# A change to a kernel

A Trainium2 kernel in raw Bass. Each change is traced through the code before it is run; then its result is given, and at the end why.

## The inputs

From the reference program:

~~~python
kernel_name = 'mk_adaln_ffn_d2_seqx_r8_9b0f8c'
~~~

The reference program's inputs, by name, type and shape:

~~~text
x: float32 [64, 32, 512]
cond_128: float32 [64, 128]
fside_S_0: float32 [32]
L0_cond_W0: float32 [128, 128]
L0_cond_b0: float32 [128]
L0_cond_W1: float32 [128, 128]
L0_cond_b1: float32 [128]
L0_cond_W2: float32 [128, 8]
L0_cond_b2: float32 [8]
L0_cond_weight: float32 [8, 32, 32, 1]
L0_cond_bias_k: float32 [8, 32]
L0_ffn_gate_w: int32 [512, 1792]
L0_ffn_gate_z: int32 [4, 1792]
L0_ffn_gate_s: float32 [4, 1792]
L0_ffn_up_w: int32 [512, 1792]
L0_ffn_up_z: int32 [4, 1792]
L0_ffn_up_s: float32 [4, 1792]
L0_ffn_down_w: int32 [1792, 512]
L0_ffn_down_z: int32 [14, 512]
L0_ffn_down_s: float32 [14, 512]
L1_cond_weight: float32 [32, 8, 9]
L1_cond_c_weight: float32 [32, 128]
L1_ffn_gate: float32 [8, 16]
L1_ffn_kernel: float32 [512, 512]
L1_ffn_bias: float32 [512]
L1_ffn_lora_A: float32 [16, 32, 512]
L1_ffn_lora_B: float32 [16, 512, 32]
L1_ffn_lora_A_shared: float32 [32, 512]
L1_ffn_lora_B_shared: float32 [512, 32]
~~~

## The kernel

This version passes the check below. Parts that the changes do not touch are left out, as marked.

~~~python
from contextlib import ExitStack
import concourse.bass as bass
from concourse import mybir
F32 = mybir.dt.float32
F32R = mybir.dt.float32r
I32 = mybir.dt.int32
ALU = mybir.AluOpType
ACT = mybir.ActivationFunctionType
AX = mybir.AxisListType
P = 128
B, S, H = 64, 32, 512
I = 1792
G = H // P
IT = I // P
TOK = 512
TB = B * S // TOK
BB = TOK // S
UNITS = TB * IT
PH = 4
C = H // P
KX = 8
NL, R = 16, 32
GB = 8
QB = 4
NQ = B // QB
BANKS = 8
# ... lines 27 to 35 stand in the diff
def spans(widths):
    at, out = 0, {}
    for name, w in widths.items():
        out[name] = (at, at + w)
        at += w
# ... lines 41 to 46 stand in the diff
        out.append((tile, engine))
    def zero(it, kind):
        add("act" if kind == 2 else "dve", "zero", it, kind)
    start_codes = [(it, kind) for it in range(AHEAD) for kind in range(3)]
    def codes(n):
        for _ in range(min(n, len(start_codes))):
            zero(*start_codes.pop(0))
    add("act", "hid", 0)
    add("act", "hid", 1)
    add("act", "logit")
    add("dve", "ctx")
    codes(2)
    add("dve", "att")
    codes(4)
    add("act", "agg", 0)
    codes(3)
    for c in range(G):
# ... lines 64 to 70 stand in the diff
            if u < UNITS:
                add("act" if g == 0 else "dve", "gate", u, g)
                if g == 2 and tb + 1 < TB and MIX_AT < it <= MIX_AT + G:
                    add("dve", "mix", tb + 1, it - MIX_AT - 1)
                if g == 1 and prep:
                    zero(u + AHEAD, 0)
                add("act" if g == 0 else "dve", "up", u, g)
                if g in (1, 2) and prep:
                    zero(u + AHEAD, g)
            if u >= LAG:
# ... lines 81 to 106 stand in the diff
    turns = {"act": 0, "dve": 0}
    freed_at = []
    for _, engine in ring:
        turns[engine] += 1
        freed_at.append((engine, turns[engine]))
    with ExitStack() as ctx:
        def sb(name, shape, dt=F32):
            return ctx.enter_context(nc.sbuf_tensor(name, shape, dt))
        def sem(name):
            return ctx.enter_context(nc.semaphore(name))
        psum = ctx.enter_context(nc.psum_tensor("psum", [P, BANKS, 512], F32))
        wgu = sb("wgu", [P, IT * 2 * G * P], F32R)
# ... lines 119 to 124 left out
        blocks = sb("blocks", [P, BB // 4, P])
        load = sb("load", [P, 5120])
        agg = sb("agg", [P, TB * 4, S])
        abr = sb("abr", [64, TOK], F32R)
        convw = sb("convw", [P, 2, 3 * P], F32R)
        kc = sb("kc", [P, KEEP_W])
        onesr = sb("onesr", [64, P], F32R)
        identr = sb("identr", [P, P], F32R)
        ones = sb("ones", [1, B])
        attrep = sb("attrep", [P, 2, B])
        att_t = sb("att_t", [KX, B])
        ctxb = sb("ctxb", [P, B])
        soft = sb("soft", [B, 4 + KX])
        silu_warm = sb("silu_warm", [1, 1])
        def kept(name, rows=P):
            a, b = KEEP_AT[name]
            return kc[0:rows, a:b]
# ... lines 142 to 146 left out
        ident = kept("ident")
        acc_f = acc[:, :, :, :].rearrange("p a b t -> p (a b t)")
        def first(name, rows=P):
            a, b = START_AT[name]
            return acc_f[0:rows, a:b]
        att_wide = acc_f[0:B, 1024:1280]
        zeros_i = acc_f[0:3 * IT, 1280:1792].bitcast(I32)
        def abf(tb):
            return acc_f[0:KX, 1280:1792] if tb == 0 else load[0:KX, 4096:4608]
        hid_t = acc_f[:, 1792:1920].rearrange("p (n b) -> p n b", n=2)
        zeros_r = wgu_v[0:3 * IT, IT - 1, 1, :, :].rearrange("p g i -> p (g i)")
        stage = load[:, 0:2048].rearrange("p (s n) -> p s n", s=SLOTS)
        xrow = load[:, 2048:4096].rearrange("p (t h) -> p t h", t=4)
        chooser = load[:, 4096:5120].rearrange("p (k n) -> p k n", k=2)
# ... lines 161 to 174 stand in the diff
        start_in, keep_in, zeros_in, conv_in = sem("start_in"), sem("keep_in"), sem("zeros_in"), sem("conv_in")
        codes_in = [sem(f"codes_in{s}") for s in range(SLOTS)]
        rows_in = sem("rows_in")
        resid_in = [sem(f"resid_in{t}") for t in range(TB)]
        k_in, la_in, lb_in, shb_in = sem("k_in"), sem("la_in"), sem("lb_in"), sem("shb_in")
        stored = [sem(f"stored{i}") for i in range(3)]
        filled = sem("filled")
        freed = {"act": sem("freed_act"), "dve": sem("freed_dve")}
        memsets = sem("memsets")
        zeros_ready = sem("zeros_ready")
        down_float = sem("down_float")
        warm = sem("warm")
        negmax_ready, exp_ready = sem("negmax_ready"), sem("exp_ready")
        dve_chain = sem("dve_chain")
        att_ready = sem("att_ready")
# ... lines 190 to 192 left out
        conv_hi, conv_lo = sem("conv_hi"), sem("conv_lo")
        mix_hi = sem("mix_hi")
        blocks_ready = sem("blocks_ready")
        silu_done, prod_done, hid_hi, hid_lo = sem("silu_done"), sem("prod_done"), sem("hid_hi"), sem("hid_lo")
        added = sem("added")
        k_hi, k_lo = sem("k_hi"), sem("k_lo")
        pads = sem("pads")
        ax_pads = sem("ax_pads")
        turn_hi, back_hi, la_hi, lb_hi, ax_hi = (sem("turn_hi"), sem("back_hi"), sem("la_hi"),
                                                 sem("lb_hi"), sem("ax_hi"))
        sh_hi, sh_lo = sem("sh_hi"), sem("sh_lo")
        gsel_ready = sem("gsel_ready")
        def bank(*tile):
            return psum[:, place[tile] % BANKS, :]
        def is_filled(eng, *tile):
            eng.wait_ge(filled, place[tile] + 1)
        def is_freed(eng, *tile):
            engine, count = freed_at[place[tile]]
            eng.wait_ge(freed[engine], count)
        def choose(eng, tb):
            if tb:
                is_filled(eng, "agg", tb - 1)
            for k in range(2):
                a = attrep[:, k, tb * BB:(tb + 1) * BB].unsqueeze(2).to_broadcast([P, BB, S])
                d = kept("delta").unsqueeze(1).to_broadcast([P, BB, S])
                last = eng.tensor_tensor(chooser[:, k, :].rearrange("p (b i) -> p b i", b=BB), a, d, ALU.mult)
            last.then_inc(chooser_ready, 1)
        def bias(eng, tb):
            if tb == 1:
                is_filled(eng, "agg", TB - 1)
            if tb > 1:
                eng.wait_ge(ab_lo, tb)
            a = att_t[:, tb * BB:(tb + 1) * BB].unsqueeze(2).to_broadcast([KX, BB, S])
            b = kept("bk", KX).unsqueeze(1).to_broadcast([KX, BB, S])
            eng.tensor_tensor(abf(tb).rearrange("k (b o) -> k b o", b=BB), a, b, ALU.mult)\
               .then_inc(abf_ready, 1)
        def bias_lo(eng, tb):
# ... lines 230 to 235 stand in the diff
            def load_codes(it):
                for n in range(3 * it, 3 * it + 3):
                    if n >= SLOTS:
                        last_it, last_kind = divmod(n - SLOTS, 3)
                        if last_kind == 2:
                            sp.wait_ge(down_float, last_it + 1)
                        else:
                            is_freed(sp, "zero", last_it, last_kind)
                    sp.dma_start(stage[:, n % SLOTS, :].bitcast(I32), codes[n]).then_inc(codes_in[n % SLOTS], 16)
            def load_rows(tb):
                if tb:
                    sp.wait_ge(filled, place[("mix", tb - 1, G - 1)] + 1)
                sp.dma_start(xrow, x_rows[tb]).then_inc(rows_in, 16)
            sp.dma_start(acc_f[:, 0:START_W], start).then_inc(start_in, 16)
            sp.dma_start(kc[:, :], keep).then_inc(keep_in, 16)
# ... lines 251 to 253 left out
            sp.dma_start(conv_f, conv).then_inc(conv_in, 16)
            for it in range(2, IT):
                load_codes(it)
                if it == 4:
                    sp.dma_start(resid[:, 0:BB, :, :], x_phase[:, 0:BB]).then_inc(resid_in[0], 16)
                if it == 9:
                    load_rows(1)
            for tb in range(1, TB):
                sp.dma_start(resid[:, tb * BB:(tb + 1) * BB, :, :],
                             x_phase[:, tb * BB:(tb + 1) * BB]).then_inc(resid_in[tb], 16)
            for tb in range(2, TB):
                load_rows(tb)
# ... lines 266 to 273 stand in the diff
                is_freed(sp, "lin", tb, c)
                sp.dma_start(out[tb, c], staged[:, n % 3, :]).then_inc(stored[n % 3], 16)
            for s in range(3):
                sp.wait_ge(stored[s], 16 * len(range(s, TB * C, 3)))
        @block.tensor
        def _(pe):
            def claim(*tile):
                n = place[tile]
                if n >= BANKS:
                    engine, count = freed_at[n - BANKS]
                    pe.wait_ge(freed[engine], count)
# ... lines 285 to 294 left out
            def aggregate(tb):
                t = claim("agg", tb)
                pe.wait_ge(chooser_ready, tb + 1)
                for n in range(4):
                    for k in range(2):
                        last = pe.matmul(t[:, n * S:(n + 1) * S], chooser[:, k, n * P:(n + 1) * P],
                                         kept("wmix").rearrange("p (k o) -> p k o", k=2)[:, k, :],
                                         start=(k == 0), stop=(k == 1))
                last.then_inc(filled, 1)
            def mix(tb, c):
# ... lines 305 to 312 left out
                for n in range(4):
                    last = pe.matmul(t[:, n * P:(n + 1) * P], xrow[:, n, c * P:(c + 1) * P],
                                     blocks[:, n, :], start=False, stop=(n == 3))
                last.then_inc(filled, 1)
            def project(u, kind, g):
# ... lines 318 to 323 left out
                for half in range(2):
                    last = pe.matmul(t, wgu_v[:, it, kind, g, :], mixed_v[:, tb % 2, half, g, :],
                                     start=(half == 0), stop=(half == 1))
                last.then_inc(filled, 1)
            def down(u, c):
                it = u % IT
                t = claim("down", u, c)
                if c == 0:
                    pe.wait_ge(hid_lo, u + 1)
                    if u < IT:
                        is_freed(pe, "zero", it, 2)
                for half in range(2):
                    last = pe.matmul(t, wd_v[:, it, c, :], hid[:, u % HBUF, half, :],
                                     start=(half == 0), stop=(half == 1))
                last.then_inc(filled, 1)
            def turn(q):
                t = claim("turn", q)
                tb = q * QB // BB
                pe.wait_ge(added, (tb + 1) * IT * C)
                for j in range(QB):
                    last = pe.transpose(t[:, j * P:(j + 1) * P],
                                        resid[:, q * QB + j, :, :].rearrange("p k o -> p (k o)"), ident)
                last.then_inc(filled, 1)
            def convolve(q):
                t = claim("conv", q)
                if q == 0:
                    pe.wait_ge(conv_lo, 1)
                is_freed(pe, "turn", q)
                n = 0
                for j in range(3):
                    for w, x in ((0, 0), (0, 1), (1, 0)):
                        last = pe.matmul(t, convw[:, w, j * P:(j + 1) * P], cin[:, q % 2, x, :, j:j + P],
                                         start=(n == 0), stop=(n == 8))
                        n += 1
                last.then_inc(filled, 1)
            def turn_back(q):
                t = claim("back", q)
                is_freed(pe, "conv", q)
                for j in range(QB):
                    last = pe.transpose(t[:, j * P:(j + 1) * P], cout[:, q % 2, j, :], ident)
                last.then_inc(filled, 1)
            def gate_a(k):
                t = claim("lora_a", k)
                if k == 0:
# ... lines 368 to 374 stand in the diff
                t = claim("lora_b", half)
# ... lines 376 to 382 stand in the diff
            def lora_down(tb):
                t = claim("ax", tb)
                is_freed(pe, "back", 4 * tb + 3)
                if tb == 0:
                    is_freed(pe, "lora_a", PH - 1)
                    pe.wait_ge(sh_lo, 1)
                n = 0
                for k in range(PH):
                    for w, x in THREE:
                        last = pe.matmul(t[0:96, :], ar[:, w, k, tb, :], lin_in[:, tb % 2, x, :, k, :],
                                         start=(n == 0), stop=(n == 11))
                        n += 1
                last.then_inc(filled, 1)
            def linear(tb, c):
                t = claim("lin", tb, c)
                if tb == 0 and c == 0:
                    pe.wait_ge(k_lo, 1)
# ... lines 400 to 409 left out
                for n, (w, x) in enumerate(THREE):
                    last = pe.matmul(t, br[:, w, tb, c, :], axr[:, tb % 2, x, :], start=False, stop=(n == 2))
                last.then_inc(filled, 1)
            for (kind, *at), _ in ring:
# ... lines 414 to 421 left out
                elif kind == "logit":
# ... lines 423 to 426 left out
                    pe.matmul(t, ones[:, :], first("b2", 1), start=False, stop=True).then_inc(filled, 1)
# ... lines 428 to 467 left out
        def _(act):
# ... lines 469 to 472 left out
            def bias_hi(tb):
                act.wait_ge(abf_ready, tb + 1)
                act.wait_ge(memsets, 4)
                if tb:
                    act.wait_ge(filled, place[("mix", tb - 1, G - 1)] + 1)
                act.activation(abr[0:KX, :], abf(tb), ACT.Copy).then_inc(ab_hi, 1)
            def mixed_hi(tb, c):
                is_filled(act, "mix", tb, c)
                act.activation(mixed_v[:, tb % 2, 0, c, :], bank("mix", tb, c), ACT.Copy).then_inc(mix_hi, 1)
# ... lines 482 to 485 left out
            def first_group(u, kind):
                name = ("gate", "up")[kind]
                is_filled(act, name, u, 0)
                if u >= 2:
                    act.wait_ge(hid_lo, u - 1)
                act.activation(acc[:, u % 2, kind, :], bank(name, u, 0), ACT.Copy,
                               scale=sgu[:, u % IT, kind, 0:1]).then_inc(freed["act"], 1)
            def product_hi(u):
                act.wait_ge(prod_done, u + 1)
                act.activation(hid[:, u % HBUF, 0, :], acc[:, u % 2, 1, :], ACT.Copy).then_inc(hid_hi, 1)
            def scale_down(u, c):
                n = u * C + c
                is_filled(act, "down", u, c)
                if n >= 3:
                    act.wait_ge(added, n - 2)
                act.activation(part[:, n % 3, :], bank("down", u, c), ACT.Copy,
                               scale=sd[:, c, u % IT:u % IT + 1]).then_inc(freed["act"], 1)
            def down_to_float(it):
                n = 3 * it + 2
                act.wait_ge(codes_in[n % SLOTS], 16 * (n // SLOTS + 1))
                act.activation(wd_v[:, it, :, :].rearrange("p a b -> p (a b)"),
                               stage[:, n % SLOTS, :].bitcast(I32), ACT.Copy).then_inc(down_float, 1)
            def keep_down(it):
                is_filled(act, "zero", it, 2)
                act.activation(wd_v[:, it, :, :].rearrange("p a b -> p (a b)"), bank("zero", it, 2),
                               ACT.Copy).then_inc(freed["act"], 1)
            def keep_blocks(tb):
                is_filled(act, "agg", tb)
                if tb == 1:
                    act.wait_ge(conv_lo, 1)
                act.activation(agg[:, 4 * tb:4 * tb + 4, :],
                               bank("agg", tb)[:, 0:4 * S].rearrange("p (n o) -> p n o", n=4), ACT.Copy)\
                   .then_inc(freed["act"], 1)
            def place_blocks(tb):
                is_freed(act, "agg", tb)
                if tb:
                    act.wait_ge(filled, place[("mix", tb - 1, G - 1)] + 1)
                for j in range(4):
# ... lines 524 to 529 stand in the diff
                    act.activation(hid_t[:, at[0], :], bank("hid", at[0])[:, 0:B], ACT.Gelu,
                                   bias=first(("b0", "b1")[at[0]])).then_inc(freed["act"], 1)
                elif kind == "logit":
                    act.wait_ge(warm, 1)
                    act.activation(soft[0:1, 3:4], ones[0:1, 0:1], ACT.Exp).then_inc(warm, 1)
                    act.wait_ge(negmax_ready, 1)
                    act.activation(soft[:, 4:4 + KX], bank("logit")[0:B, 0:KX], ACT.Exp, bias=soft[:, 1:2],
                                   accum_out=soft[:, 2:3]).then_inc(freed["act"], 1)
                    act.activation(silu_warm[:, :], ones[0:1, 0:1], ACT.Silu)
# ... lines 539 to 550 left out
            act.activation(convw[:, 0, :], conv_f, ACT.Copy).then_inc(conv_hi, 1)
            for u in range(UNITS + 1):
# ... lines 553 to 566 left out
                    keep_blocks(AGG_AT.index(u) + 1)
                if tb + 1 < TB and MIX_AT < it <= MIX_AT + G:
                    mixed_hi(tb + 1, it - MIX_AT - 1)
                for c in range(1, C):
                    if c == 2 and u + AHEAD < IT:
                        keep_down(u + AHEAD)
                    if u >= LAG:
                        scale_down(u - LAG, c)
                if tb + 1 < TB and it == MIX_AT:
# ... lines 576 to 633 stand in the diff
            pool.memset(onesr[:, :].bitcast(F32), 1.0).then_inc(memsets, 1)
            pool.memset(abr[:, :].bitcast(F32), 0.0).then_inc(memsets, 1)
            pool.memset(blocks[:, :, :], 0.0).then_inc(memsets, 1)
            is_freed(pool, "att")
            pool.wait_ge(keep_in, 16)
            for (kind, *at), _ in ring:
                if kind == "agg" and at[0] + 1 < TB:
                    choose(pool, at[0] + 1)
                elif kind == "gate" and at[1] == 0:
                    tb, it = divmod(at[0], IT)
                    if tb + 1 < TB and it == MIX_AT - 2:
                        pool.wait_ge(added, (at[0] - LAG) * C)
                        bias(pool, tb + 1)
                        pool.wait_ge(abf_ready, tb + 2)
                    if tb + 1 < TB and it == MIX_AT:
                        pool.wait_ge(added, (at[0] - LAG) * C)
                        bias_lo(pool, tb + 1)
                        pool.wait_ge(ab_lo, tb + 2)
                elif kind == "down":
# ... lines 653 to 655 left out
                        pool.wait_ge(resid_in[tb], 16)
                    is_freed(pool, "down", u, c)
                    if u:
                        pool.wait_ge(added, (u - 1) * C + c + 1)
                    slot = (u * C + c) % 3
                    r = resid[:, tb * BB:(tb + 1) * BB, c, :]
                    pool.tensor_tensor(r, r, part[:, slot, :].rearrange("p (b o) -> p b o", b=BB),
                                       ALU.add).then_inc(added, 1)
            pool.wait_ge(added, UNITS * C)
# ... lines 665 to 670 stand in the diff
            def chain(ins):
                steps[0] += 1
                ins.then_inc(dve_chain, 1)
                dve.wait_ge(dve_chain, steps[0])
            def split_codes(it, kind):
                is_filled(dve, "zero", it, kind)
                n = 3 * it + kind
                dve.wait_ge(codes_in[n % SLOTS], 16 * (n // SLOTS + 1))
                if it == IT - 1 and kind == 1:
                    is_filled(dve, "zero", IT - 1, 2)
                dve.tensor_tensor(wgu_v[:, it, kind, :, :].rearrange("p a b -> p (a b)"),
                                  stage[:, n % SLOTS, :].bitcast(I32),
                                  bank("zero", it, kind), ALU.add).then_inc(freed["dve"], 1)
            def mixed_lo(tb, c):
                dve.wait_ge(mix_hi, tb * G + c + 1)
                dve.tensor_tensor(mixed_v[:, tb % 2, 1, c, :], bank("mix", tb, c),
                                  mixed_v[:, tb % 2, 0, c, :], ALU.subtract).then_inc(freed["dve"], 1)
            def add_group(u, kind, g):
                name = ("gate", "up")[kind]
                is_filled(dve, name, u, g)
                is_freed(dve, name, u, g - 1)
                a = acc[:, u % 2, kind, :]
                dve.scalar_tensor_tensor(a, bank(name, u, g), sgu[:, u % IT, kind, g:g + 1], a,
                                         ALU.mult, ALU.add).then_inc(freed["dve"], 1)
            def product(u):
                dve.wait_ge(silu_done, u + 1)
                is_freed(dve, "up", u, G - 1)
                dve.tensor_tensor(acc[:, u % 2, 1, :], acc[:, u % 2, 0, :], acc[:, u % 2, 1, :],
                                  ALU.mult).then_inc(prod_done, 1)
            def product_lo(u):
# ... lines 701 to 788 stand in the diff
                                                     shb_f,
                                                     br[64:96, 0, h, :, :].rearrange("p c m -> p (c m)"),
                                                     ALU.subtract)
                        last.then_inc(sh_lo, 1)
                elif kind == "conv":
                    q = at[0]
                    is_filled(dve, "conv", q)
                    dve.tensor_tensor(cout[:, q % 2, :, :],
                                      bank("conv", q).rearrange("p (b m) -> p b m", b=QB),
                                      ctxb[:, q * QB:(q + 1) * QB].unsqueeze(2).to_broadcast([P, QB, P]),
                                      ALU.add).then_inc(freed["dve"], 1)
                elif kind == "back":
                    q = at[0]
                    dve.wait_ge(back_hi, q + 1)
                    rows = slice((q % 4) * QB, (q % 4 + 1) * QB)
                    dve.tensor_tensor(lin_in[:, (q // 4) % 2, 1, rows, :, :],
                                      bank("back", q).rearrange("p (b k o) -> p b k o", b=QB, k=PH),
                                      lin_in[:, (q // 4) % 2, 0, rows, :, :], ALU.subtract)\
                       .then_inc(freed["dve"], 1)
                elif kind == "lora_a":
                    k = at[0]
                    dve.wait_ge(la_hi, k + 1)
                    dve.tensor_tensor(ar[:, 1, k, :, 0:64],
                                      bank("lora_a", k)[:, 0:GB * R].rearrange("p (t r) -> p t r", t=TB),
                                      ar[:, 0, k, :, 0:64], ALU.subtract).then_inc(freed["dve"], 1)
                elif kind == "lora_b":
                    dve.wait_ge(lb_hi, at[0] + 1)
                    for h in range(2):
                        tb = 2 * at[0] + h
                        last = dve.tensor_tensor(br[0:64, 1, tb, :, :].rearrange("p c m -> p (c m)"),
# ... lines 819 to 821 left out
                    last.then_inc(freed["dve"], 1)
                elif kind == "ax":
                    tb = at[0]
                    dve.wait_ge(ax_hi, tb + 1)
                    t = bank("ax", tb)
                    for rows, cols in ((slice(0, 32), slice(0, 256)), (slice(32, 64), slice(256, 512)),
                                       (slice(64, 96), slice(0, 512))):
                        last = dve.tensor_tensor(axr[rows, tb % 2, 1, cols], t[rows, cols],
                                                 axr[rows, tb % 2, 0, cols], ALU.subtract)
                    last.then_inc(freed["dve"], 1)
                elif kind == "lin":
                    tb, c = at
                    n = tb * C + c
                    is_filled(dve, "lin", tb, c)
                    if n < 3:
                        dve.wait_ge(added, UNITS * C)
                    else:
                        dve.wait_ge(stored[n % 3], 16 * (n // 3))
                    dve.scalar_tensor_tensor(staged[:, n % 3, :].rearrange("p (b o) -> p b o", b=BB),
                                             bank("lin", tb, c).rearrange("p (b o) -> p b o", b=BB),
# ... lines 842 to 847 stand in the diff
        a = a.reshape(a.shape[0], -1)
        return np.concatenate([a, np.zeros((rows - a.shape[0], a.shape[1]), a.dtype)]) if a.shape[0] < rows else a
    def phase_cols(a):
        return a.reshape(*a.shape[:-1], P, C).swapaxes(-1, -2)
    x = d["x"]
    conv = np.zeros((3, PH, S, PH, S), np.float32)
    w = d["L1_cond_weight"]
    for j in range(3):
# ... lines 856 to 862 left out
    start = dict(
        w0=d["L0_cond_W0"], w1=d["L0_cond_W1"], w2=d["L0_cond_W2"], emb=d["cond_128"].T,
        cw=np.tile(d["L1_cond_c_weight"].T, (1, PH)), b0=d["L0_cond_b0"][:, None], b1=d["L0_cond_b1"][:, None],
        fside=np.tile(d["fside_S_0"], PH)[:, None], b2=d["L0_cond_b2"][None, :])
    sgu = np.stack([d["L0_ffn_gate_s"], d["L0_ffn_up_s"]])
    keep = dict(
        ident=np.eye(P, dtype=np.float32), delta=np.tile(np.eye(S, dtype=np.float32), (P // S, 1)),
        wmix=d["L0_cond_weight"][..., 0].reshape(2, 4, S, S).transpose(1, 3, 0, 2),
        gate=np.repeat(d["L1_ffn_gate"].T.reshape(4, 4, 1, GB), R, axis=2).transpose(1, 2, 0, 3).reshape(P, 4 * GB),
        sgu=sgu.reshape(2, G, IT, P).transpose(3, 2, 0, 1),
        sd=phase_cols(d["L0_ffn_down_s"]).transpose(2, 1, 0),
        bias=d["L1_ffn_bias"].reshape(P, C), bk=d["L0_cond_bias_k"],
        sha=d["L1_ffn_lora_A_shared"].T.reshape(P, PH, R))
# ... lines 876 to 885 left out
    arrays = dict(
        start=np.concatenate([padded(start[n]) for n in START], axis=1),
        keep=np.concatenate([padded(keep[n]) for n in KEEP], axis=1),
        conv=conv.reshape(3, P, P).transpose(1, 0, 2).reshape(P, CONV_W), codes=codes, zeros=zeros, x_rows=x.reshape(TB, 4, P, H).transpose(0, 2, 1, 3),
        x_phase=x.reshape(B, S, P, PH).transpose(2, 0, 3, 1), k_raw=k, lora_a=la.reshape(P, 4, H),
        lora_b=lb, shared_b=shb)
# ... lines 892 to 905 left out
~~~

## The check

Each version is built for the chip and then run in the instruction-level simulator with its race detector on. The run must end, and the outputs must be finite and agree with the reference within bounds. A version can fail by a data race, a semaphore race, a deadlock, NaN or inf, wrong values, a read of memory that it has not written, or a refusal by the build. The simulator fills memory that was never written with NaN and refuses most reads of bytes that still belong to an earlier tile.

## Change 1, to the kernel above

~~~diff
--- before.py
+++ after.py
@@ -27,9 +27,11 @@
 LAG = 2
 HBUF = LAG + 1
 SLOTS = 4
-AHEAD = 5
-AGG_AT = (0, 2, 4)
+AHEAD = 4
+AGG_AT = (1, 3, 5)
 MIX_AT = 8
+WOVEN = {UNITS - 2: 2, UNITS - 1: 3, UNITS: 3}
+LORA_A_AT, LORA_B_AT = (1, 2), (3, 4)
 START = dict(w0=128, emb=B, b0=1, w1=128, b1=1, w2=KX, b2=KX, cw=128, fside=1)
 CONV_W = 3 * P
 KEEP = dict(ident=128, delta=32, wmix=2 * 32, gate=4 * GB, sgu=IT * 2 * G, sd=C * IT, bias=C, bk=32, sha=PH * R)
@@ -41,6 +43,28 @@
     return out, at
 START_AT, START_W = spans(START)
 KEEP_AT, KEEP_W = spans(KEEP)
+def second_layer():
+    out = []
+    def add(engine, *tile):
+        out.append((tile, engine))
+    add("dve", "turn", 0)
+    for q in range(NQ + 5):
+        if q + 1 < NQ:
+            add("dve", "turn", q + 1)
+        if q < NQ:
+            add("dve", "conv", q)
+        if 1 <= q <= NQ:
+            add("dve", "back", q - 1)
+        if q in LORA_A_AT:
+            for k in range(2):
+                add("dve", "lora_a", 2 * LORA_A_AT.index(q) + k)
+        if q in LORA_B_AT:
+            add("dve", "lora_b", LORA_B_AT.index(q))
+        if q >= 4 and q % 4 == 0 and q // 4 <= TB:
+            add("dve", "ax", q // 4 - 1)
+        if q >= 5 and (q - 5) // 4 < TB:
+            add("dve", "lin", (q - 5) // 4, (q - 5) % 4)
+    return out
 def ring_order():
     out = []
     def add(engine, *tile):
@@ -64,7 +88,8 @@
         add("dve", "mix", 0, c)
         codes(1)
     codes(3 * AHEAD)
-    for u in range(UNITS + LAG - 1):
+    second = second_layer()
+    for u in range(UNITS + LAG):
         tb, it = divmod(u, IT)
         for g in range(G):
             prep = u + AHEAD < IT
@@ -81,26 +106,8 @@
                 add("act", "down", u - LAG, g)
             if g == 0 and u in AGG_AT:
                 add("act", "agg", AGG_AT.index(u) + 1)
-    add("dve", "turn", 0)
-    for q in range(NQ + 5):
-        if q + 1 < NQ:
-            add("dve", "turn", q + 1)
-        if q < NQ:
-            add("dve", "conv", q)
-        if q == 0:
-            for c in range(C):
-                add("act", "down", UNITS - 1, c)
-        if 1 <= q <= NQ:
-            add("dve", "back", q - 1)
-        if 1 <= q <= 2:
-            add("dve", "lora_a", 2 * q - 2)
-            add("dve", "lora_a", 2 * q - 1)
-            add("dve", "lora_b", q - 1)
-        if q >= 4 and q % 4 == 0 and q // 4 <= TB:
-            add("dve", "ax", q // 4 - 1)
-        if q >= 5 and (q - 5) // 4 < TB:
-            add("dve", "lin", (q - 5) // 4, (q - 5) % 4)
-    return out
+        out += [second.pop(0) for _ in range(WOVEN.get(u, 0))]
+    return out + second
 def ffn_block_kernel(nc, start, keep, conv, codes, zeros, x_rows, x_phase, k_raw, lora_a, lora_b, shared_b, out):
     ring = ring_order()
     place = {tile: n for n, (tile, _) in enumerate(ring)}
@@ -161,14 +168,17 @@
         conv_f = agg[:, 4:16, :].rearrange("p n o -> p (n o)")
         k_f = load[:, 0:2048]
         la_f = load[:, 2048:4096].rearrange("p (k n) -> p k n", k=4)
-        lb_f = load[:, 0:2048].rearrange("p (k n) -> p k n", k=4)
-        shb_f = blocks[64:96, :, :].rearrange("p a b -> p (a b)")
-        kr = wgu[:, 0:4096].rearrange("p (h k c m) -> p h k c m", h=2, k=PH, c=C)
-        ar = wgu[:, 4096:7168].rearrange("p (h k t r) -> p h k t r", h=2, k=PH, t=TB)
-        br = wgu[0:96, 7168:11264].rearrange("p (h t c m) -> p h t c m", h=2, t=TB, c=C)
-        cin = wgu[:, 11264:11264 + 2 * 2 * QB * 130].rearrange("p (s h b m) -> p s h b m", s=2, h=2, b=QB)
-        cout = acc_f[:, 0:1024].rearrange("p (s b m) -> p s b m", s=2, b=QB)
-        gsel = acc_f[:, 1024:2048].rearrange("p (k n) -> p k n", k=4)
+        lb_f = la_f
+        shb_f = acc_f[64:96, 0:512]
+        cin = wgu[:, 0:2080].rearrange("p (s h b m) -> p s h b m", s=2, h=2, b=QB)
+        kr = wgu[:, 2080:6176].rearrange("p (h k c m) -> p h k c m", h=2, k=PH, c=C)
+        ar = wgu[:, 6176:9248].rearrange("p (h k t r) -> p h k t r", h=2, k=PH, t=TB)
+        br = wgu[0:96, 9248:13344].rearrange("p (h t c m) -> p h t c m", h=2, t=TB, c=C)
+        cout = load[:, 4096:5120].rearrange("p (s b m) -> p s b m", s=2, b=QB)
+        gsel_two = (agg[:, :, :].rearrange("p (k b) r -> p k (b r)", k=2),
+                    blocks[:, :, :].rearrange("p (k b) r -> p k (b r)", k=2))
+        def gsel(n):
+            return gsel_two[n // 2][:, n % 2, :]
         lin_in = mixed[:, :, :, :].rearrange("p s h (b k o) -> p s h b k o", b=BB, k=PH)
         axr = hid[0:96, :, :, :]
         staged = part
@@ -230,6 +240,8 @@
             eng.wait_ge(ab_hi, tb + 1)
             eng.tensor_tensor(abr[32:32 + KX, :], abf(tb), abr[0:KX, :], ALU.subtract)\
                .then_inc(ab_lo, 1)
+        rest = [tile for tile, _ in second_layer()]
+        woven = {u: [rest.pop(0) for _ in range(n)] for u, n in WOVEN.items()}
         block = ctx.enter_context(nc.Block())
         @block.sync
         def _(sp):
@@ -266,8 +278,9 @@
             sp.wait_ge(filled, place[("mix", TB - 1, G - 1)] + 1)
             sp.dma_start(k_f, k_raw).then_inc(k_in, 16)
             sp.dma_start(la_f, lora_a).then_inc(la_in, 16)
+            sp.wait_ge(hid_lo, UNITS)
             sp.dma_start(shb_f, shared_b).then_inc(shb_in, 16)
-            sp.wait_ge(k_lo, 1)
+            is_filled(sp, "lora_a", PH - 1)
             sp.dma_start(lb_f, lora_b).then_inc(lb_in, 16)
             for n in range(TB * C):
                 tb, c = divmod(n, C)
@@ -368,7 +381,7 @@
                     pe.wait_ge(gsel_ready, 1)
                     pe.wait_ge(la_in, 16)
                 for n in range(4):
-                    last = pe.matmul(t[:, 0:GB * R], la_f[:, n, k * P:(k + 1) * P], gsel[:, n, :],
+                    last = pe.matmul(t[:, 0:GB * R], la_f[:, n, k * P:(k + 1) * P], gsel(n),
                                      start=(n == 0), stop=(n == 3))
                 last.then_inc(filled, 1)
             def gate_b(half):
@@ -376,7 +389,7 @@
                 if half == 0:
                     pe.wait_ge(lb_in, 16)
                 for n in range(4):
-                    last = pe.matmul(t, gsel[:, n, half * P:(half + 1) * P], lb_f[:, n, :],
+                    last = pe.matmul(t, gsel(n)[:, half * P:(half + 1) * P], lb_f[:, n, :],
                                      start=(n == 0), stop=(n == 3))
                 last.then_inc(filled, 1)
             THREE = ((0, 0), (0, 1), (1, 0))
@@ -524,6 +537,58 @@
                     r = slice(S * j, S * j + S)
                     last = act.activation(blocks[r, :, r], agg[r, 4 * tb:4 * tb + 4, :], ACT.Copy)
                 last.then_inc(blocks_ready, 1)
+            def turned_hi(q):
+                is_filled(act, "turn", q)
+                if q == 0:
+                    act.wait_ge(pads, 1)
+                act.activation(cin[:, q % 2, 0, :, 1:1 + P],
+                               bank("turn", q).rearrange("p (b m) -> p b m", b=QB), ACT.Copy)\
+                   .then_inc(turn_hi, 1)
+            def back_in_hi(q):
+                is_filled(act, "back", q)
+                act.activation(lin_in[:, (q // 4) % 2, 0, (q % 4) * QB:(q % 4 + 1) * QB, :, :],
+                               bank("back", q).rearrange("p (b k o) -> p b k o", b=QB, k=PH), ACT.Copy)\
+                   .then_inc(back_hi, 1)
+            def second_layer_tile(kind, *at):
+                if kind == "turn":
+                    turned_hi(*at)
+                    if at[0] == 2:
+                        act.wait_ge(k_in, 16)
+                        act.activation(kr[:, 0].rearrange("p k c m -> p (k c m)"), k_f, ACT.Copy)\
+                           .then_inc(k_hi, 1)
+                    if at[0] == 3:
+                        for h in range(TB):
+                            last = act.activation(ar[:, 0, :, h, 64:96],
+                                                  kept("sha").rearrange("p (k r) -> p k r", k=PH), ACT.Copy)
+                        last.then_inc(sh_hi, 1)
+                    if at[0] == 4:
+                        act.wait_ge(shb_in, 16)
+                        for h in range(TB):
+                            last = act.activation(br[64:96, 0, h, :, :].rearrange("p c m -> p (c m)"),
+                                                  shb_f, ACT.Copy)
+                        last.then_inc(sh_hi, 1)
+                elif kind == "back":
+                    back_in_hi(*at)
+                elif kind == "lora_a":
+                    is_filled(act, "lora_a", at[0])
+                    act.activation(ar[:, 0, at[0], :, 0:64],
+                                   bank("lora_a", at[0])[:, 0:GB * R].rearrange("p (t r) -> p t r", t=TB),
+                                   ACT.Copy).then_inc(la_hi, 1)
+                elif kind == "lora_b":
+                    is_filled(act, "lora_b", at[0])
+                    for h in range(2):
+                        last = act.activation(
+                            br[0:64, 0, 2 * at[0] + h, :, :].rearrange("p c m -> p (c m)"),
+                            bank("lora_b", at[0])[64 * h:64 * h + 64, :], ACT.Copy)
+                    last.then_inc(lb_hi, 1)
+                elif kind == "ax":
+                    tb = at[0]
+                    is_filled(act, "ax", tb)
+                    t = bank("ax", tb)
+                    act.wait_ge(ax_pads, 2)
+                    act.activation(axr[0:32, tb % 2, 0, 0:256], t[0:32, 0:256], ACT.Copy)
+                    act.activation(axr[32:64, tb % 2, 0, 256:512], t[32:64, 256:512], ACT.Copy)
+                    act.activation(axr[64:96, tb % 2, 0, :], t[64:96, :], ACT.Copy).then_inc(ax_hi, 1)
             for (kind, *at), _ in ring[:place["gate", 0, 0]]:
                 if kind == "hid":
                     is_filled(act, "hid", at[0])
@@ -576,58 +641,12 @@
                     place_blocks(tb + 1)
                 if tb + 1 < TB and it == MIX_AT - 1:
                     bias_hi(tb + 1)
-            def turned_hi(q):
-                is_filled(act, "turn", q)
-                if q == 0:
-                    act.wait_ge(pads, 1)
-                act.activation(cin[:, q % 2, 0, :, 1:1 + P],
-                               bank("turn", q).rearrange("p (b m) -> p b m", b=QB), ACT.Copy)\
-                   .then_inc(turn_hi, 1)
-            def back_in_hi(q):
-                is_filled(act, "back", q)
-                act.activation(lin_in[:, (q // 4) % 2, 0, (q % 4) * QB:(q % 4 + 1) * QB, :, :],
-                               bank("back", q).rearrange("p (b k o) -> p b k o", b=QB, k=PH), ACT.Copy)\
-                   .then_inc(back_hi, 1)
-            for (kind, *at), _ in ring[place[("turn", 0)]:]:
-                if kind == "down":
-                    scale_down(*at)
-                elif kind == "turn":
-                    turned_hi(*at)
-                    if at[0] == 1:
-                        act.wait_ge(k_in, 16)
-                        act.activation(kr[:, 0].rearrange("p k c m -> p (k c m)"), k_f, ACT.Copy)\
-                           .then_inc(k_hi, 1)
-                        for h in range(TB):
-                            last = act.activation(ar[:, 0, :, h, 64:96],
-                                                  kept("sha").rearrange("p (k r) -> p k r", k=PH), ACT.Copy)
-                        last.then_inc(sh_hi, 1)
-                        act.wait_ge(shb_in, 16)
-                        for h in range(TB):
-                            last = act.activation(br[64:96, 0, h, :, :].rearrange("p c m -> p (c m)"),
-                                                  shb_f, ACT.Copy)
-                        last.then_inc(sh_hi, 1)
-                elif kind == "back":
-                    back_in_hi(*at)
-                elif kind == "lora_a":
-                    is_filled(act, "lora_a", at[0])
-                    act.activation(ar[:, 0, at[0], :, 0:64],
-                                   bank("lora_a", at[0])[:, 0:GB * R].rearrange("p (t r) -> p t r", t=TB),
-                                   ACT.Copy).then_inc(la_hi, 1)
-                elif kind == "lora_b":
-                    is_filled(act, "lora_b", at[0])
-                    for h in range(2):
-                        last = act.activation(
-                            br[0:64, 0, 2 * at[0] + h, :, :].rearrange("p c m -> p (c m)"),
-                            bank("lora_b", at[0])[64 * h:64 * h + 64, :], ACT.Copy)
-                    last.then_inc(lb_hi, 1)
-                elif kind == "ax":
-                    tb = at[0]
-                    is_filled(act, "ax", tb)
-                    t = bank("ax", tb)
-                    act.wait_ge(ax_pads, 2)
-                    act.activation(axr[0:32, tb % 2, 0, 0:256], t[0:32, 0:256], ACT.Copy)
-                    act.activation(axr[32:64, tb % 2, 0, 256:512], t[32:64, 256:512], ACT.Copy)
-                    act.activation(axr[64:96, tb % 2, 0, :], t[64:96, :], ACT.Copy).then_inc(ax_hi, 1)
+                for tile in woven.get(u, ()):
+                    second_layer_tile(*tile)
+            for c in range(C):
+                scale_down(UNITS - 1, c)
+            for tile in rest:
+                second_layer_tile(*tile)
         @block.gpsimd
         def _(pool):
             pool.memset(ones[:, :], 1.0).then_inc(memsets, 1)
@@ -665,6 +684,10 @@
             pool.memset(axr[0:32, :, :, 256:512].bitcast(F32), 0.0).then_inc(ax_pads, 1)
             pool.wait_ge(ax_pads, 1)
             pool.memset(axr[32:64, :, :, 0:256].bitcast(F32), 0.0).then_inc(ax_pads, 1)
+            pool.wait_ge(ax_pads, 2)
+            pool.wait_ge(k_hi, 1)
+            pool.tensor_tensor(kr[:, 1].rearrange("p k c m -> p (k c m)"), k_f,
+                               kr[:, 0].rearrange("p k c m -> p (k c m)"), ALU.subtract).then_inc(k_lo, 1)
         @block.vector
         def _(dve):
             steps = [0]
@@ -701,88 +724,30 @@
                 dve.wait_ge(hid_hi, u + 1)
                 dve.tensor_tensor(hid[:, u % HBUF, 1, :], acc[:, u % 2, 1, :], hid[:, u % HBUF, 0, :],
                                   ALU.subtract).then_inc(hid_lo, 1)
-            dve.wait_ge(zeros_in, 16)
-            dve.tensor_scalar(zeros_r, zeros_i, -1.0, None, ALU.mult)
-            dve.wait_ge(keep_in, 16)
-            dve.tensor_copy(identr[:, :], ident).then_inc(zeros_ready, 1)
-            for (kind, *at), _ in ring[:place["gate", 0, 0]]:
-                if kind == "zero" and at[1] < 2:
-                    split_codes(*at)
-                elif kind == "logit":
-                    is_filled(dve, "logit")
-                    chain(dve.reduce_max(soft[:, 0:1], bank("logit")[0:B, 0:KX], AX.X))
-                    dve.tensor_scalar(soft[:, 1:2], soft[:, 0:1], -1.0, None, ALU.mult).then_inc(negmax_ready, 1)
-                elif kind == "ctx":
-                    is_filled(dve, "ctx")
-                    dve.tensor_scalar(ctxb[:, :], bank("ctx")[:, 0:B], first("fside"), None, ALU.add)\
-                       .then_inc(freed["dve"], 1)
-                elif kind == "att":
-                    is_freed(dve, "logit")
-                    chain(dve.reciprocal(soft[:, 3:4], soft[:, 2:3]))
-                    dve.tensor_scalar(att_wide.rearrange("b (k i) -> b k i", k=KX),
-                                      soft[:, 4:4 + KX].unsqueeze(2).to_broadcast([B, KX, R]), soft[:, 3:4],
-                                      None, ALU.mult).then_inc(att_ready, 1)
-                    is_filled(dve, "att")
-                    dve.tensor_copy(attrep[:, :, :].rearrange("p k b -> p (k b)"), bank("att")[:, 0:2 * B])
-                    dve.tensor_copy(att_t[:, :], bank("att")[0:KX, 2 * B:3 * B]).then_inc(freed["dve"], 1)
-                    is_freed(dve, "att")
-                    choose(dve, 0)
-                    bias(dve, 0)
-                elif kind == "agg":
-                    dve.wait_ge(memsets, 3)
-                    bias_lo(dve, 0)
-                elif kind == "mix":
-                    mixed_lo(0, at[1])
-            dve.wait_ge(conv_hi, 1)
-            dve.tensor_tensor(convw[:, 1, :], conv_f, convw[:, 0, :], ALU.subtract).then_inc(conv_lo, 1)
-            for u in range(UNITS + 1):
-                tb, it = divmod(u, IT)
-                prep = u + AHEAD < IT
-                if u < UNITS:
-                    add_group(u, 0, 1)
-                    if prep:
-                        split_codes(u + AHEAD, 0)
-                if u >= 1:
-                    product(u - 1)
-                if u < UNITS:
-                    add_group(u, 1, 1)
-                    if prep:
-                        split_codes(u + AHEAD, 1)
-                    add_group(u, 0, 2)
-                if u >= 1:
-                    product_lo(u - 1)
-                if tb + 1 < TB and MIX_AT < it <= MIX_AT + G:
-                    mixed_lo(tb + 1, it - MIX_AT - 1)
-                if u < UNITS:
-                    add_group(u, 1, 2)
-                    add_group(u, 0, 3)
-                    add_group(u, 1, 3)
-                if u == UNITS - 1:
-                    dve.memset(cin[:, :, :, :, 0:130:129].rearrange("p s h b e -> p (s h b) e").bitcast(F32),
-                               0.0).then_inc(pads, 1)
-            dve.wait_ge(hid_lo, UNITS)
-            dve.tensor_tensor(gsel.rearrange("p k (b r) -> p (k b) r", r=R),
-                              kept("gate").unsqueeze(2).to_broadcast([P, 4 * GB, R]),
-                              kept("delta").unsqueeze(1).to_broadcast([P, 4 * GB, R]), ALU.mult)\
-               .then_inc(gsel_ready, 1)
-            for (kind, *at), _ in ring[place[("turn", 0)]:]:
+            def select_gates():
+                for half in range(2):
+                    last = dve.tensor_tensor(
+                        gsel_two[half].rearrange("p k (b r) -> p (k b) r", r=R),
+                        kept("gate")[:, 2 * GB * half:2 * GB * (half + 1)].unsqueeze(2).to_broadcast([P, 2 * GB, R]),
+                        kept("delta").unsqueeze(1).to_broadcast([P, 2 * GB, R]), ALU.mult)
+                last.then_inc(gsel_ready, 1)
+            def second_layer_tile(kind, *at):
                 if kind == "turn":
                     q = at[0]
+                    if q == 1:
+                        select_gates()
                     dve.wait_ge(turn_hi, q + 1)
                     dve.tensor_tensor(cin[:, q % 2, 1, :, 1:1 + P],
                                       bank("turn", q).rearrange("p (b m) -> p b m", b=QB),
                                       cin[:, q % 2, 0, :, 1:1 + P], ALU.subtract).then_inc(freed["dve"], 1)
-                    if q == 2:
-                        dve.wait_ge(k_hi, 1)
-                        dve.tensor_tensor(kr[:, 1].rearrange("p k c m -> p (k c m)"), k_f,
-                                          kr[:, 0].rearrange("p k c m -> p (k c m)"), ALU.subtract)\
-                           .then_inc(k_lo, 1)
+                    if q == 3:
                         dve.wait_ge(sh_hi, 1)
                         for h in range(TB):
                             last = dve.tensor_tensor(ar[:, 1, :, h, 64:96],
                                                      kept("sha").rearrange("p (k r) -> p k r", k=PH),
                                                      ar[:, 0, :, h, 64:96], ALU.subtract)
                         last.then_inc(sh_lo, 1)
+                    if q == 4:
                         dve.wait_ge(sh_hi, 2)
                         for h in range(TB):
                             last = dve.tensor_tensor(br[64:96, 1, h, :, :].rearrange("p c m -> p (c m)"),
@@ -842,6 +807,69 @@
                                              kept("bias")[:, c:c + 1],
                                              resid[:, tb * BB:(tb + 1) * BB, c, :],
                                              ALU.add, ALU.add).then_inc(freed["dve"], 1)
+            dve.wait_ge(zeros_in, 16)
+            dve.tensor_scalar(zeros_r, zeros_i, -1.0, None, ALU.mult)
+            dve.wait_ge(keep_in, 16)
+            dve.tensor_copy(identr[:, :], ident).then_inc(zeros_ready, 1)
+            for (kind, *at), _ in ring[:place["gate", 0, 0]]:
+                if kind == "zero" and at[1] < 2:
+                    split_codes(*at)
+                elif kind == "logit":
+                    is_filled(dve, "logit")
+                    chain(dve.reduce_max(soft[:, 0:1], bank("logit")[0:B, 0:KX], AX.X))
+                    dve.tensor_scalar(soft[:, 1:2], soft[:, 0:1], -1.0, None, ALU.mult).then_inc(negmax_ready, 1)
+                elif kind == "ctx":
+                    is_filled(dve, "ctx")
+                    dve.tensor_scalar(ctxb[:, :], bank("ctx")[:, 0:B], first("fside"), None, ALU.add)\
+                       .then_inc(freed["dve"], 1)
+                elif kind == "att":
+                    is_freed(dve, "logit")
+                    chain(dve.reciprocal(soft[:, 3:4], soft[:, 2:3]))
+                    dve.tensor_scalar(att_wide.rearrange("b (k i) -> b k i", k=KX),
+                                      soft[:, 4:4 + KX].unsqueeze(2).to_broadcast([B, KX, R]), soft[:, 3:4],
+                                      None, ALU.mult).then_inc(att_ready, 1)
+                    is_filled(dve, "att")
+                    dve.tensor_copy(attrep[:, :, :].rearrange("p k b -> p (k b)"), bank("att")[:, 0:2 * B])
+                    dve.tensor_copy(att_t[:, :], bank("att")[0:KX, 2 * B:3 * B]).then_inc(freed["dve"], 1)
+                    is_freed(dve, "att")
+                    choose(dve, 0)
+                    bias(dve, 0)
+                elif kind == "agg":
+                    dve.wait_ge(memsets, 3)
+                    bias_lo(dve, 0)
+                elif kind == "mix":
+                    mixed_lo(0, at[1])
+            dve.wait_ge(conv_hi, 1)
+            dve.tensor_tensor(convw[:, 1, :], conv_f, convw[:, 0, :], ALU.subtract).then_inc(conv_lo, 1)
+            for u in range(UNITS + 1):
+                tb, it = divmod(u, IT)
+                prep = u + AHEAD < IT
+                if u < UNITS:
+                    add_group(u, 0, 1)
+                    if prep:
+                        split_codes(u + AHEAD, 0)
+                if u >= 1:
+                    product(u - 1)
+                if u < UNITS:
+                    add_group(u, 1, 1)
+                    if prep:
+                        split_codes(u + AHEAD, 1)
+                    add_group(u, 0, 2)
+                if u >= 1:
+                    product_lo(u - 1)
+                if tb + 1 < TB and MIX_AT < it <= MIX_AT + G:
+                    mixed_lo(tb + 1, it - MIX_AT - 1)
+                if u < UNITS:
+                    add_group(u, 1, 2)
+                    add_group(u, 0, 3)
+                    add_group(u, 1, 3)
+                if u == UNITS - 4:
+                    dve.memset(cin[:, :, :, :, 0:130:129].rearrange("p s h b e -> p (s h b) e").bitcast(F32),
+                               0.0).then_inc(pads, 1)
+                for tile in woven.get(u, ()):
+                    second_layer_tile(*tile)
+            for tile in rest:
+                second_layer_tile(*tile)
 def lay_out(d):
     import numpy as np
     def padded(a, rows=P):
~~~

### Trace

1. The diff, hunk by hunk.
- Constants: AHEAD 4, AGG_AT (1,3,5), WOVEN {54:2, 55:3, 56:3} (UNITS = 4·14 = 56).
- `second_layer()`: turn, conv, back, lora, ax and lin tiles as their own list.
- `ring_order`: u runs to 57; woven tiles follow units 54, 55, 56.
- Views: `lb_f = la_f` (load 2048:4096), `shb_f` in acc_f 0:512, `cin` at wgu 0:2080, `kr` 2080:6176, `ar` 6176:9248, `br` 9248:13344, `cout` load 4096:5120, `gsel` over `agg` and `blocks`.
- `rest`, `woven`.
- SP: `hid_lo` wait before the `shb_f` load; the `lb_f` load waits on lora_a 3 instead of `k_lo`.
- PE: `gsel(n)`.
- ACT: second-layer tiles woven in; `kr` hi at turn 2, `ar` at 3, `br` at 4; down 55 after the loop.
- Pool: takes the `kr` lo subtract, `k_lo`.
- DVE: `select_gates` at turn 1; pad memset at u = 52; the `hid_lo` wait before gsel is removed.

2. Ring and free counts. Second list: turn0, turn1, conv0, turn2, conv1, back0, lora_a0, lora_a1, turn3, conv2, back1, lora_a2, lora_a3, turn4. So woven[54] = turn0, turn1; woven[55] = conv0, turn2, conv1; woven[56] = back0, lora_a0, lora_a1. Ring: unit 56 carries down 54, then woven[56], then down 55 (u = 57), then `rest`. All woven tiles are freed by "dve"; DVE runs them at the end of trip u, after `add_group(u, 1, 3)`, which is ring order. ACT frees down 54 in trip 56, then down 55 in the loop after; the `freed["act"]` order holds.

3. Early phase. With AHEAD 4 there are 12 start codes; `codes(2)`, `codes(4)`, `codes(3)` take 9, mix 0..2 take one each, mix 3 pops none. The chooser for tb+1 is built after agg tb is filled, by the `is_filled` wait in `choose`. `keep_blocks(1)` at u = 1 overwrites `conv_f` behind `act.wait_ge(conv_lo, 1)`, and DVE raises `conv_lo` before its unit loop. Lines 553 to 566, holding the rest of the ACT trip, are left out.

4. Pad memset into `cin` at u = 52. wgu holds 1024 columns per it, so 0:2080 covers it 0, 1 and 32 columns of it 2. Last PE reads: units 42, 43, 44. Before the memset DVE has passed `is_filled(dve, name, u, g)` for unit 52. `filled` is raised only by PE matmuls, and the Trainium skill's "TensorE: Matmul & The Clock Gate" states matmuls complete in program order. Closed. Conv 0 reads the pads behind `is_freed(pe, "turn", 0)`, reached through `turn_hi`, itself behind `act.wait_ge(pads, 1)`.

5. Turn 0 and 1 need `added` ≥ 1·14·4 = 56, met since unit 15. Turn q+2 rewrites `cin[:, q % 2]`: ACT waits until turn q+2 itself is filled. Turn 2 follows conv0 in the ring, turn 3 follows conv1, so the reading matmuls are done.

6. `kr` hi at turn 2 writes 2080:4128 (it 2 to 4, units 44 to 46), behind turn 2 filled, which follows up 55. Pool writes `kr[:, 1]` behind `pool.wait_ge(k_hi, 1)`; operands `k_f` and `kr` are SBUF, same partitions, and Pool's `bias_lo` already reads an F32R operand and writes an F32R output from SBUF only. `k_f` is no longer overwritten, since `lb_f` moved. PE waits `k_lo` at lin 0; Pool gets there after `added` = 224, which needs down 55, earlier than lin in the ring. No cycle.

7. `ar` (it 6 to 9) and `br` (it 9 to 13). lora_a0 is written in trip 56 behind its own fill, after gate/up 55. The shared `ar` columns 64:96 come at turn 3, `br[64:96]` at turn 4, `br[0:64]` at lora_b: all follow unit 55 on PE. `zeros_r` (13824:14336) lies outside. Readers: `lora_down` waits `is_freed(pe, "lora_a", 3)` and `sh_lo` ≥ 1; lines 400 to 409 of `linear` are left out, and DVE frees ax 0 after its turn 4 and lora_b work in any case.

8. `select_gates` overwrites `agg` and `blocks` with the `hid_lo` wait gone. Is it ordered after the old readers? Last `agg` reader is `place_blocks(3)` on ACT at u = 36; last `blocks` readers are the mix 3 matmuls, units 37 to 40. DVE ran `mixed_lo(3, 3)` behind `mix_hi` = 16, which follows `is_filled(act, "mix", 3, 3)`, and `dve.wait_ge(turn_hi, 1)` at turn 0. The mix matmuls consume `blocks`, signalled by `blocks_ready` on the last `place_blocks` copy. Ordered through ACT and PE. Shapes: `agg` [P,16,32] as k = 2 gives [P,2,256]; `blocks` [P,4,128] gives [P,2,256]; both become [P,16,32], matching `[P, 2 * GB, R]`, and the gate slice 16·half is 16 wide. Index n = 2·half + k agrees with `gsel_two[n // 2][:, n % 2, :]`. Each view groups adjacent dense dims. Both halves are written before `gsel_ready`, waited at lora_a0.

9. `cout` in load 4096:5120 shares bytes with `chooser` and `abf(tb ≥ 1)`. Chooser is last read by agg 3 (PE, u = 5). `abf(3)` is read by `bias_hi(3)` and Pool's `bias_lo(3)`; Pool follows it with `pool.wait_ge(ab_lo, tb + 2)` and later raises `added`, and ACT's `scale_down` waits on those counts before `turn_hi`, which DVE waits on. Conv 0 is therefore after both. Reuse: conv 2 writes slot 0 behind its fill, which follows back0; conv1 precedes back0 but uses slot 1.

10. Back0 writes `lin_in` slot 0 in `mixed`. Unit 55 has tb 3, slot 1; slot 0 was last read at unit 41. Back0's fill follows both anyway.

11. SP. `shb_f` = acc[64:96, 0, 0]. Its last users are unit 54's gate, silu and product; `hid_lo` = 56 follows `product_lo(55)`, chained through `prod_done` 56 and `hid_hi` 56, with `hid_lo` 55 behind `product(54)` by the same chain. Unit 55 uses acc slot 1. The `lb_f` load waits `is_filled(sp, "lora_a", 3)`, the last read of `la_f`. lora_a3 precedes turn4 and lora_b0, so `shb_in` and `lb_in` arrive with no cycle. DVE's two inputs for `br[64:96, 1]` both start at partition 64.

12. Deadlock at the seam. Trip 54: ACT frees down 52, then copies turn0, turn1; DVE has finished up 54. PE's first claims in unit 55 reach eight places back, into unit 54's tail, and later ones the two turns, all freed without unit 55. Trip 55: conv0 needs turn0 freed; turn2 claims a bank from unit 55's g ≥ 1 tiles. Down 54 needs `hid_lo` 55: `product_lo(54)` in DVE trip 55, before the woven tiles. Down 55 needs `hid_lo` 56: DVE trip 56 runs `product(55)`, `product_lo(55)` before back0, and ACT's matching silu and `product_hi` precede its woven tiles, which close the trip. DVE trip 55's conv1 needs only turn1 freed. ACT's `k_in` wait at turn 2 is met since mix 3. Down 55 claims banks of down 54 and woven[56], freed in trip 56. `is_freed(pe, "back", 3)` for ax 0: back3 precedes ax 0 at q = 4.

13. Weighing. No printed line gives an unordered access, a miscount or a cycle. The riskiest new access is `select_gates` writing `agg` and `blocks`; it is closed by `dve.wait_ge(turn_hi, q + 1)` at turn 0 and the `mix_hi` wait in `mixed_lo`. The remaining risk sits in the unprinted ACT trip under the new AHEAD and AGG_AT. The version should pass.

Verdict before the run: it passes the check (chance of passing: 77 in 100).

### Result

The version passed the check.

## Why change 1 passed

A near version failed with a data race:

~~~text
RaceCondition: Serialization hazard (Pool instruction with Q7 core 0 writing SBUF partitions 32-47 then Pool instruction with Q7 core 2 writing SBUF partitions 32-47): the earlier instruction is Pool instruction #247 and engine Pool is only synchronized with Pool instructions through #246 when the current instruction issues; two Q7 cores both reading, or both writing, the same 16 SBUF partitions at the same time can corrupt data and hang the Pool engine (seen on trn2 hardware). Make the Pool engine wait for the earlier instruction's completion before it issues the current one.
Earlier instruction:
[cut]
~~~

From that version to this one:

~~~diff
--- before.py
+++ after.py
@@ -685,4 +685,5 @@
             pool.wait_ge(ax_pads, 1)
             pool.memset(axr[32:64, :, :, 0:256].bitcast(F32), 0.0).then_inc(ax_pads, 1)
+            pool.wait_ge(ax_pads, 2)
             pool.wait_ge(k_hi, 1)
             pool.tensor_tensor(kr[:, 1].rearrange("p k c m -> p (k c m)"), k_f,
~~~

The weakest place is the new Pool subtract into `kr[:, 1]`, issued right after `pool.memset(axr[32:64, :, :, 0:256]...)`. The two write different tensors, `hid` and `wgu`, so no bytes are shared. The rule comes from the message: two Q7 cores writing the same 16 SBUF partitions at once can corrupt data and hang Pool. The Trainium skill's "GPSIMD Engine Reference" adds that consecutive Pool instructions are no barrier between the cores.

Cores are counted from the operand's start partition. The memset starts at 32, so its core 0 writes 32-47. The subtract starts at 0, so its core 2 writes 32-47. That is the pair of cores the near version's message names; the text of instruction #247 is cut, but the one line that differs adds only the wait on that memset.

`pool.wait_ge(k_hi, 1)` does not help: ScalarE raises `k_hi` at turn 2, which says nothing of Pool's memset. `pool.wait_ge(ax_pads, 2)` does: each memset adds 1 to `ax_pads` on completion, so 2 means both have landed before the subtract issues. In the kernel before the change no printed Pool instruction followed that memset, so no such wait was needed.

The other reused bytes hold through `filled`, `freed` and counts chained to them such as `mix_hi`, `turn_hi` and `added`; the `shb_f` load holds through `sp.wait_ge(hid_lo, UNITS)`, and the `lb_f` load through `is_filled(sp, "lora_a", PH - 1)`.

The trace in hindsight. The pass was reached without checking its nearest risk: steps 1 and 6 never mention `pool.wait_ge(ax_pads, 2)` or the preceding memset, and step 13 ranks `select_gates` riskiest. Steps 2 and 8 carried the forecast.

Step 12, "Down 55 claims banks of down 54 and woven[56]", is false: eight places back lie conv 1 and down 54 c 0 to 2. "conv1 needs only turn1 freed" is false: its `claim` also waits for gate (55, 2), freed earlier in that trip. Neither forms a cycle.

Step 12's silu and `product_hi` order and step 7's `linear` readers rested on left-out lines. The pass settles the doubt on `AHEAD` and `AGG_AT` for the simulator; the chip is not run.

To carry over. When a change adds a Pool instruction after another Pool instruction with a different start partition, count the Q7 cores from each start and check that a wait or an explicit drain on Pool covers the earlier one's completion wherever two cores both read, or both write, the same 16 partitions, even in different tensors.
